# A change to a kernel

A Trainium2 kernel in raw Bass. Each change is traced through the code before it is run; then its result is given, and at the end why.

## The inputs

From the reference program:

~~~python
kernel_name = 'mk_adaln_attn_ffn_d2_seqx_r8_71c9fd'
~~~

The reference program's inputs, by name, type and shape:

~~~text
x: float32 [64, 32, 512]
itok_B_78_3631: int32 [64]
itok_B_0_4: int32 [64]
itok_B_6_15: int32 [64]
itok_B_0_7: int32 [64]
L0_cond_log_dt: float32 [32]
L0_cond_C: float32 [32, 64, 2]
L0_cond_log_A_real: float32 [32, 64]
L0_cond_A_imag: float32 [32, 64]
L0_cond_D: float32 [32]
L0_attn_wq: float32 [512, 6144]
L0_attn_wkv: float32 [512, 8256]
L0_attn_wo: float32 [4096, 512]
L0_cond2_weight: float32 [512, 512]
L0_cond2_bias: float32 [512]
L0_cond2_lora_A: float32 [5, 512, 32]
L0_cond2_lora_B: float32 [512, 32]
L0_ffn_w_gate: float32 [8, 170, 64]
L0_ffn_w_up: float32 [8, 170, 64]
L0_ffn_w_down: float32 [8, 64, 170]
L1_cond_base_weight: float32 [512, 512]
L1_cond_base_bias: float32 [512]
L1_cond_lora_A_w: float32 [32, 16, 512]
L1_cond_lora_B_w: float32 [32, 512, 16]
L1_attn_bv_q: float32 [4, 128]
L1_attn_bv_k: float32 [4, 128]
L1_attn_bv_v: float32 [4, 128]
L1_cond2_W: float32 [512, 512]
L1_cond2_Wr: float32 [8, 512]
L1_cond2_A: float32 [8, 16, 512]
L1_cond2_B: float32 [8, 512, 16]
L1_ffn_W_base: float32 [512, 512]
L1_ffn_b_base: float32 [512]
L1_ffn_W_router: float32 [8, 512]
L1_ffn_b_router: float32 [8]
L1_ffn_lora_A: float32 [8, 512, 16]
L1_ffn_lora_B: float32 [8, 16, 512]
~~~

## The kernel

This version passes the check below. Parts that the changes do not touch are left out, as marked.

~~~python
from contextlib import ExitStack
import numpy as np
import concourse.bass as bass
from concourse import mybir
F32 = mybir.dt.float32
F32R = mybir.dt.float32r
I32 = mybir.dt.int32
U32 = mybir.dt.uint32
ACT = mybir.ActivationFunctionType
ALU = mybir.AluOpType
AX_X = mybir.AxisListType.X
P = 128
BATCH, SEQ, DIM = 64, 32, 512
TOK = BATCH * SEQ
KC = DIM // P
TT = 512
NT = TOK // TT
# ... lines 18 to 29 left out
HID = OCT * OH
HT = -(-HID // P)
HTP = -(-HT // NT) * NT
TERN_DOWN = HTP // NT * DIM // 2
TERN = [(0, HID), (HID, HID), (2 * HID, TERN_DOWN), (2 * HID + TERN_DOWN, TERN_DOWN)]
# ... lines 35 to 62 left out
def constant_table():
# ... lines 64 to 77 left out
    fields = {
# ... lines 79 to 81 left out
        "feature": P * np.arange(KC)[None] + (P - 1 - p)[:, None],
# ... lines 83 to 108 left out
def build_program(nc, t):
    _, CONST = constant_table()
    ctx = ExitStack()
    with ctx:
# ... lines 113 to 124 left out
        def const(name):
            a, b = CONST[name]
            return consts[:, a:b]
# ... lines 128 to 147 left out
        s4d_and_convolution(nc, t, sb, sem, const, consts, resid, psum, kernel_rows, kept, later, y_hi, y_lo, wraw, raw_loaded)
        attention(nc, t, sb, sem, const, mm3, resid, psum, kept, y_hi, y_lo, wraw, raw_loaded)
        attn.close()
        later["ranks_raw"], later["ranks"] = overlaid(ctx, "ranks", [P, 4, TT])
        octonion_ffn(nc, t, sb, sem, overlaid, const, mm3, resid, psum, kept_raw, kept, later)
        layer_one(nc, t, sb, sem, const, mm3, resid, psum, kept_raw, kept, later)
def wait_apart(engine, semaphore, value, passed):
    engine.wait_ge(semaphore, value)
    engine.sem_inc(passed, 1)
def chained(engine, semaphore):
    n = [0]
    def then(ins):
        n[0] += 1
        ins.then_inc(semaphore, 1)
        engine.wait_ge(semaphore, n[0])
    def tt(out, a, b, op):
        then(engine.tensor_tensor(out, a, b, op))
    def ts(out, a, s1, s2, op0, op1=None):
        then(engine.tensor_scalar(out, a, s1, s2, op0, *(() if op1 is None else (op1,))))
    def stt(out, a, s, b, op0, op1):
        then(engine.scalar_tensor_tensor(out=out, in0=a, scalar=s, in1=b, op0=op0, op1=op1))
    return then, tt, ts, stt
def exp_minus_1(then, tt, ts, stt, engine, x, em1, two_k, tmp):
    t0, t1, t2 = tmp
    ts(t0, x, 1.4426950408889634, MAGIC, ALU.mult, ALU.add)
    ts(t0, t0, MAGIC, None, ALU.subtract)
    stt(t1, t0, -LN2_HI, x, ALU.mult, ALU.add)
    stt(t1, t0, -LN2_LO, t1, ALU.mult, ALU.add)
    ts(t0, t0, 127.0, 8388608.0, ALU.add, ALU.mult)
    then(engine.tensor_copy(two_k.bitcast(I32), t0))
    ts(t2, t1, 1 / 40320.0, 1 / 5040.0, ALU.mult, ALU.add)
# ... lines 179 to 182 left out
    ts(t0, two_k, 1.0, None, ALU.subtract)
    tt(em1, t2, t0, ALU.add)
def s4d_and_convolution(nc, t, sb, sem, const, consts, resid, psum, kernel_rows, kept, later, y_hi, y_lo, wraw,
                        raw_loaded):
    ctx = ExitStack()
    with ctx:
# ... lines 189 to 191 left out
        PB, NCB = TT // (KC * BATCH), 4
# ... lines 193 to 198 left out
        lensi = sb(ctx, "lensi", [P, BATCH], I32)
        lens = sb(ctx, "lens", [P, BATCH])
        mask = sb(ctx, "mask", [P, KC, BATCH])
# ... lines 202 to 206 left out
        skip = sb(ctx, "skip", [LI, SEQ * LJ])
# ... lines 208 to 210 left out
        prm_in, params_in, x_in, const_in = (sem(ctx, n) for n in ("prm_in", "params_in", "x_in", "const_in"))
        step, pool_step = sem(ctx, "s4d_step"), sem(ctx, "pool_step")
        small_ready, ct_ready = sem(ctx, "small_ready"), sem(ctx, "ct_ready")
        trig_ready, trig_done = sem(ctx, "trig_ready"), sem(ctx, "trig_done")
        mag_ready, mag_done = sem(ctx, "mag_ready"), sem(ctx, "mag_done")
        factors_ready, kernels_done = sem(ctx, "factors_ready"), sem(ctx, "kernels_done")
# ... lines 217 to 220 left out
        conv_done, bank_free = sem(ctx, "conv_done"), sem(ctx, "bank_free")
# ... lines 222 to 231 left out
        def low_part(it, k, s):
            at = bass.ds(it * (PB * NCB) + (k * PB + s), 1)
# ... lines 234 to 237 left out
        def _(sp):
            sp.dma_start(prm[:], t["s4d"]).then_inc(prm_in, 16)
            sp.dma_start(consts[:], t["consts"]).then_inc(const_in, 16)
            sp.dma_start(skip[:], t["skip"]).then_inc(params_in, 16)
            sp.dma_start(lensi[:], t["lengths"]).then_inc(params_in, 16)
# ... lines 243 to 273 left out
            store_rows(1)
            load_four(HALF // NB - 1)
            sp.wait_ge(rows_stored, 48)
            with sp.Fori(HALF // NB, SEQ // NB) as it:
                load_four(it)
        @block.vector
        def _(dve):
            then, tt, ts, stt = chained(dve, step)
            def per_lag(a, n):
                return a.unsqueeze(2).broadcast_to([P, a.shape[1], n])
            def per_position(a, n=HALF):
                return a.unsqueeze(1).broadcast_to([P, n, a.shape[1]])
            dve.wait_ge(prm_in, 16)
            logs = prm[:, 0:2, :].rearrange("p a h -> p (a h)")
            exp_minus_1(then, tt, ts, stt, dve, logs, sk[:, 0, :], sk[:, 1, :], [sk[:, i, :] for i in (2, 3, 4)])
            ts(sk[:, 0, :], sk[:, 0, :], 1.0, None, ALU.add)
            stt(da, ar, -1.0, dt, ALU.mult, ALU.mult)
            dve.sem_inc(small_ready, 1)
            tt(db, ai, dt, ALU.mult)
            ang, turn = sk[:, 7, :], sk[:, 2, :]
            then(dve.tensor_copy(ang[:, 0:SEQ], db))
            ts(ang[:, SEQ:], db, 0.5, None, ALU.mult)
            ts(turn, ang, 0.15915494309189535, MAGIC, ALU.mult, ALU.add)
            ts(turn, turn, MAGIC, None, ALU.subtract)
            for part in TWO_PI:
                stt(ang, turn, -part, ang, ALU.mult, ALU.add)
            ts(ang, ang, PI_IN, -PI_IN, ALU.min, ALU.max)
            dve.sem_inc(small_ready, 1)
            dve.wait_ge(const_in, 16)
            tt(mag[:], per_lag(da, LI + LJ), per_position(const("lags")[:, LI:], SEQ), ALU.mult)
            dve.sem_inc(mag_ready, 1)
            tt(sk[:, 3, 0:SEQ], ar, ar, ALU.mult)
            tt(sk[:, 4, 0:SEQ], ai, ai, ALU.mult)
            tt(sk[:, 3, 0:SEQ], sk[:, 3, 0:SEQ], sk[:, 4, 0:SEQ], ALU.add)
            then(dve.reciprocal(inv, sk[:, 3, 0:SEQ]))
            dve.sem_inc(small_ready, 1)
            def tables(half, between=None):
                part = slice(half * HALF, (half + 1) * HALF)
                th, tn = theta[:, part, :], turns[:, part, :]
                tt(th, per_lag(db[:, part], NW), per_position(const("lags")), ALU.mult)
                stt(tn, th, 0.15915494309189535, per_position(const("turns")), ALU.mult, ALU.add)
                if between:
                    between()
                ts(tn, tn, MAGIC, MAGIC, ALU.add, ALU.subtract)
                for p in TWO_PI:
                    stt(th, tn, -p, th, ALU.mult, ALU.add)
                tt(th, th, per_position(const("angles")), ALU.add)
                ts(th, th, PI_IN, -PI_IN, ALU.min, ALU.max)
                dve.sem_inc(trig_ready, 1)
            def factors(half):
                part = slice(half * HALF, (half + 1) * HALF)
                dve.wait_ge(trig_done, half + 2)
                tt(right[:, part, :], theta[:, part, 2 * LI:], mag[:, part, LI:], ALU.mult)
                dve.wait_ge(ct_ready, 1)
                lf, tn = left[:, part, :], turns[:, part, 0:LI]
                tt(lf, theta[:, part, 0:LI], per_lag(ctr[:, part], LI), ALU.mult)
                tt(tn, theta[:, part, LI:2 * LI], per_lag(cti[:, part], LI), ALU.mult)
                tt(lf, lf, tn, ALU.add)
                tt(lf, lf, mag[:, part, 0:LI], ALU.mult)
                dve.sem_inc(factors_ready, 1)
            def kernels(half):
                dve.wait_ge(kernels_done, half + 1)
                cols = slice(half * HALF * LJ, (half + 1) * HALF * LJ)
                tt(rows[:, cols], psum[0:LI, 5 + half, :], skip[:, cols], ALU.add)
                dve.sem_inc(rows_ready, 1)
            def mask_turn(it):
                for k in range(NCB):
                    dve.wait_ge(conv_done, it * NCB + (k + 1))
                    dve.wait_ge(ymask_free, it * NCB + (k + 1))
                    dve.tensor_tensor(ymask[:, k % 2, :].rearrange("p (s n) -> p s n", s=PB),
                                      psum[:, k, :].rearrange("p (s n) -> p s n", s=PB),
                                      mask[:].rearrange("p c b -> p (c b)").unsqueeze(1)
                                      .broadcast_to([P, PB, KC * BATCH]), ALU.mult).then_inc(masked, 1)
                    dve.wait_ge(masked, it * NCB + (k + 1))
                    dve.sem_inc(bank_free, 1)
                    if k:
                        second_low(it, k - 1)
                second_low(it, NCB - 1)
            def second_low(it, k):
                dve.wait_ge(y_hi_done, it * (PB * NCB) + (k * PB + PB))
# ... lines 354 to 368 stand in the diff
            then(dve.tensor_reduce(ffn[:, 4:7], base, AX_X, ALU.add, apply_absolute_value=True))
            stt(l1[:, 32:44], l1[:, 20:32], -1.0, l1[:, 20:32], ALU.mult, ALU.max)
            dve.sem_inc(sums_ready, 1)
            ts(l1[:, 44:56], l1[:, 20:32], 0.0, 2.0, ALU.is_ge, ALU.mult)
            ts(l1[:, 44:56], l1[:, 44:56], 1.0, None, ALU.subtract)
            then(dve.tensor_copy(ids[:], ids_i[:]))
            for k in range(2):
                ts(later["label_mask"][:, k, :], ids[:, 0:BATCH], const("labeler")[:, k:k + 1], 0.5, ALU.is_equal, ALU.mult)
            rows_f = ids[:, BATCH:BATCH + BATCH // ABATCH]
            ts(rows_f, rows_f, 0.0, ADA - 1.0, ALU.max, ALU.min)
            ts(rows_f, rows_f, float(AR), const("adapter_rank"), ALU.mult, ALU.add)
            then(dve.tensor_copy(later["rows"][:], rows_f))
            lang = later["lang"][:]
            tt(lang, ids[:, BATCH + BATCH // ABATCH:].unsqueeze(2).broadcast_to([P, TOK // P, NE]),
               const("iota").unsqueeze(1).broadcast_to([P, TOK // P, NE]), ALU.is_equal)
            ts(lang, lang, 5.0, None, ALU.mult)
            with dve.Fori(1, SEQ // (PB * NCB) - 1) as it:
                mask_turn(it)
            dve.wait_ge(sums_done, 2)
            ts(ffn[:, 10:13], psum[:, 4, 0:3], 1.0 / float(OCT * OH * OD), None, ALU.mult)
            ts(ffn[:, 13:16], ffn[:, 10:13], 0.5, None, ALU.mult)
            ts(ffn[:, 16:19], ffn[:, 10:13], -0.5, None, ALU.mult)
            stt(l1[:, 32:44], psum[:, 4, 4:16], 1.0 / P, l1[:, 44:56], ALU.mult, ALU.mult)
            tt(l1[:, 8:12], l1[:, 32:36], l1[:, 36:40], ALU.mult)
            then(dve.tensor_copy(l1[:, 12:16], l1[:, 40:44]))
            mask_turn(SEQ // (PB * NCB) - 1)
        @block.scalar
        def _(act):
            act.wait_ge(small_ready, 2)
            act.activation(sk[:, 8, :], sk[:, 7, :], ACT.Sin).then_inc(trig_done, 1)
            act.wait_ge(mag_ready, 1)
            act.activation(mag[:], mag[:], ACT.Exp).then_inc(mag_done, 1)
            def sines(half):
                part = slice(half * HALF, (half + 1) * HALF)
                act.wait_ge(trig_ready, half + 1)
                act.activation(theta[:, part, :], theta[:, part, :], ACT.Sin).then_inc(trig_done, 1)
            sines(0)
            for p in range(NT):
                act.wait_ge(raw_loaded[p], 16)
                at = slice(p * PIECE, (p + 1) * PIECE)
                act.activation(kept[:, 0, at], wraw[:, at], ACT.Copy).then_inc(w0_hi_done, 1)
            sines(1)
            with act.Fori(0, SEQ // (PB * NCB)) as it:
                for k in range(NCB):
                    act.wait_ge(masked, it * NCB + (k + 1))
                    for s in range(PB):
                        dst = y_hi[:].rearrange("p c (b s) -> p c b s", s=SEQ)[:, :, :, bass.ds(it * (PB * NCB) + (k * PB + s), 1)]
                        act.activation(dst.rearrange("p c b s -> p c (b s)"), ymask[:, k % 2, s * KC * BATCH:(s + 1) * KC * BATCH]
                                       .rearrange("p (c b) -> p c b", c=KC), ACT.Copy).then_inc(y_hi_done, 1)
        @block.gpsimd
        def _(pool):
            then, tt, ts, _ = chained(pool, pool_step)
            def stt(out, a, scalar, other, op0, op1):
                ts(b, a, scalar, None, op0)
                tt(out, b, other, op1)
            pool.wait_ge(small_ready, 1)
            em1, vers, e1r, e1i, cosb, ur, ui, a, b = (sk[:, i, 0:SEQ] for i in range(9, 18))
            exp_minus_1(then, tt, ts, stt, pool, da, em1, vers, [e1r, e1i, cosb])
            pool.wait_ge(trig_done, 1)
            s1, s2 = sk[:, 8, 0:SEQ], sk[:, 8, SEQ:]
            tt(vers, s2, s2, ALU.mult)
            ts(vers, vers, -2.0, None, ALU.mult)
            ts(cosb, vers, 1.0, None, ALU.add)
            tt(e1r, em1, cosb, ALU.mult)
            tt(e1r, e1r, vers, ALU.add)
            ts(e1i, em1, 1.0, None, ALU.add)
            tt(e1i, e1i, s1, ALU.mult)
            tt(ur, cr, e1r, ALU.mult)
            tt(a, ci, e1i, ALU.mult)
            tt(ur, ur, a, ALU.subtract)
            tt(ui, cr, e1i, ALU.mult)
            tt(a, ci, e1r, ALU.mult)
            tt(ui, ui, a, ALU.add)
            pool.wait_ge(small_ready, 3)
            tt(a, ui, ai, ALU.mult)
            tt(b, ur, ar, ALU.mult)
            tt(a, a, b, ALU.subtract)
            tt(a, a, inv, ALU.mult)
            ts(ctr, a, 2.0, None, ALU.mult)
            tt(a, ur, ai, ALU.mult)
# ... lines 449 to 451 left out
            ts(cti, a, -2.0, None, ALU.mult)
            pool.sem_inc(ct_ready, 1)
# ... lines 454 to 457 left out
            pool.sem_inc(ymask_free, 2)
            with pool.Fori(0, SEQ // (PB * NCB)) as it:
                for k in range(NCB):
                    pool.wait_ge(y_hi_done, it * (PB * NCB) + (k * PB + PB - 1))
                    pool.tensor_tensor(*low_part(it, k, 0), ALU.subtract).then_inc(ymask_free, 1)
        @block.tensor
        def _(pe):
            def kernels(half):
                pe.wait_ge(factors_ready, half + 1)
                for h in range(HALF):
                    mm = pe.matmul(psum[0:LI, 5 + half, h * LJ:(h + 1) * LJ], left[:, half * HALF + h, :],
                                   right[:, half * HALF + h, :], start=True, stop=True)
                mm.then_inc(kernels_done, 1)
            def convolve(it):
                for k in range(NCB):
                    pe.wait_ge(bank_free, it * NCB + (k + 1))
                    for s in range(PB):
                        h = k * PB + s
                        pe.wait_ge(hankel_in[h % NB], it * (16 * PB * NCB // NB) + 16 * (h // NB + 1))
                        for d in range(KC):
                            n = KC - d
                            u = resid[:].rearrange("p c (b s) -> p c b s", s=SEQ)[:, 0:n, :, bass.ds(it * (PB * NCB) + h, 1)]
# ... lines 480 to 485 left out
            kernels(0)
            pe.wait_ge(x_in, 16 * KC)
            convolve(0)
            kernels(1)
            with pe.Fori(1, SEQ // (PB * NCB) - 1) as it:
                convolve(it)
            pe.wait_ge(sums_ready, 1)
            pe.matmul(psum[:, 4, 0:3], const("ones"), ffn[:, 4:7], start=True, stop=True).then_inc(sums_done, 1)
            pe.matmul(psum[:, 4, 4:16], const("ones"), l1[:, 32:44], start=True, stop=True).then_inc(sums_done, 1)
            convolve(SEQ // (PB * NCB) - 1)
def attention(nc, t, sb, sem, const, mm3, resid, psum, kept, y_hi, y_lo, wraw, raw_loaded):
# ... lines 497 to 500 left out
    with ctx:
# ... lines 502 to 537 left out
        def _(pool):
            pool.memset(w_hi[1][:, OOFF:].bitcast(F32), 0.0).then_inc(out_cleared, 1)
            pool.memset(w_lo[1][:, OOFF:].bitcast(F32), 0.0).then_inc(out_cleared, 1)
            pool.sem_inc(lo_split, NT)
# ... lines 542 to 550 left out
        def _(act):
# ... lines 552 to 572 left out
            act.sem_inc(hi_split, NT)
            act.sem_inc(proj_free, 3)
# ... lines 575 to 580 left out
        def _(dve):
# ... lines 582 to 592 left out
            def softmax(S):
                n = [0]
                def then(ins):
                    n[0] += 1
                    ins.then_inc(soft_step, 1)
                    dve.wait_ge(soft_step, S * NSOFT + n[0])
                dve.wait_ge(scores_done, S + 1)
                blocks = psum[:, 3:5, :].rearrange("p a (s n) -> p (a s) n", n=P)
                for b in range(P // SEQ):
                    q = slice(b * SEQ, (b + 1) * SEQ)
                    ins = dve.scalar_tensor_tensor(
                        out=sc[q, :, :], in0=blocks[q, :, b * SEQ:(b + 1) * SEQ], scalar=SCALE0,
                        in1=const("causal_add")[q, :].unsqueeze(1).broadcast_to([SEQ, NBK, SEQ]),
# ... lines 606 to 622 left out
            dve.sem_inc(tail_free, 3)
            dve.wait_ge(cleared, 2)
            dve.sem_inc(prob_ready, 1)
# ... lines 626 to 705 left out
def octonion_ffn(nc, t, sb, sem, overlaid, const, mm3, resid, psum, kept_raw, kept, later):
    ctx = ExitStack()
    with ctx:
# ... lines 709 to 724 left out
        tern_in = [sem(ctx, f"tern_in{i}") for i in range(len(TERN))]
        tern_step, tern_ready, signed = sem(ctx, "tern_step"), sem(ctx, "tern_ready"), sem(ctx, "signed")
# ... lines 727 to 731 left out
            sem(ctx, n) for n in ("up_done", "gate_done", "hid_done", "h_hi_done", "h_ready"))
        down_done, down_free = sem(ctx, "down_done"), sem(ctx, "down_free")
        raw_in = sem(ctx, "l1_raw_in")
        passed = sem(ctx, "ffn_passed")
        A_OFF, B_OFF = KC * DIM, KC * DIM + KC * LAB * LR
        LINKS = 2 * len(TERN)
        def c2(off, n=P):
            return c2_hi[:, off:off + n], c2_lo[:, off:off + n]
        def piece(k):
            return work[:, TERN[k][0]:TERN[k][0] + TERN[k][1]]
        def tern_dst(k, tile, up, down):
            if k < 2:
                return up[:, k, bass.ds(tile, 1), :].rearrange("p c n -> p (c n)")
            w = TERN[k][1]
            return down[:, bass.ds(tile * (2 * w) + (k - 2) * w, w)]
        def cols(a, c, tile):
            return a[:, c, bass.ds(tile * TT, TT)]
        s_gate, s_up, s_down = small[:, 10:11], small[:, 11:12], small[:, 12:13]
        with nc.Block() as block:
            @block.sync
            def _(sp):
                def load(tile, k):
                    a, w = TERN[k]
                    sp.dma_start(piece(k), t["oct_w"][bass.ds(tile, 1), :, a:a + w].rearrange("g p n -> (g p) n")
                                 ).then_inc(tern_in[k], 16)
                for k in range(len(TERN)):
                    load(0, k)
                with sp.Fori(1, NT) as tile:
                    for k in range(len(TERN)):
                        sp.wait_ge(tern_ready, tile * len(TERN) + (k + 1 - len(TERN)))
                        load(tile, k)
                sp.wait_ge(z_done, NT * KC)
                raw = kept_raw[:].rearrange("p a n -> p (a n)")
                for a, b in L1_PIECES:
                    sp.dma_start(raw[:, a:b], t["l1_w"][:, a:b]).then_inc(raw_in, 16)
                sp.wait_ge(raw_in, 16 * len(L1_PIECES))
            @block.scalar
            def _(act):
                def x_high(tile):
                    for c in range(KC):
                        wait_apart(act, x_used, tile * KC + (c + 1), passed)
                        act.activation(x_hi[:, c, :], cols(resid, c, tile), ACT.Copy).then_inc(x_hi_done, 1)
                def z_high(tile, c):
                    if c == 0:
                        wait_apart(act, up_done, tile * HT, passed)
                    act.activation(z_hi[:, c, :], cols(zf, c, tile), ACT.Copy).then_inc(z_hi_done, 1)
                def ranks_high(tile):
                    act.wait_ge(masked, tile * 3 + 3)
                    act.activation(rank_hi, rank, ACT.Copy).then_inc(rank_hi_done, 1)
                def save_z(tile):
                    for m in range(KC):
                        wait_apart(act, z_done, tile * KC + (m + 1), passed)
                        act.activation(cols(zf, m, tile), psum[:, 4 + m, :], ACT.Identity,
                                       bias=small[:, m:m + 1]).then_inc(z_saved, 1)
                def hidden(tile, last):
                    for h in range(HT):
                        r = min(P, HID - h * P)
                        act.wait_ge(up_done, tile * HT + (h + 1))
                        act.activation(gate[0:r, h % 2, :], psum[0:r, 2 * (h % 2), :], ACT.Silu,
                                       scale=s_gate[0:r, :]).then_inc(gate_done, 1)
                        if h == HT - 1 and not last:
                            z_high(tile + 1, 0)
                        act.wait_ge(hid_done, tile * HT + (h + 1))
                        act.activation(h_hi[0:r, h % 3, :], hid[0:r, h % 3, :], ACT.Copy).then_inc(h_hi_done, 1)
                    if not last:
                        for c in range(1, KC):
                            z_high(tile + 1, c)
                act.sem_inc(z_saved, KC)
                x_high(0)
                with act.Fori(0, NT - 1) as tile:
                    ranks_high(tile)
                    x_high(tile + 1)
                    save_z(tile)
                ranks_high(NT - 1)
                act.wait_ge(x_used, KC * (NT + 1))
                for c in range(KC):
                    act.activation(z_hi[:, c, :], zf[:, c, 0:TT], ACT.Copy).then_inc(z_hi_done, 1)
                save_z(NT - 1)
                with act.Fori(0, NT - 1) as tile:
                    hidden(tile, False)
# ... lines 812 to 819 stand in the diff
                def z_low(tile, c):
                    dve.wait_ge(z_hi_done, tile * KC + (c + 1))
                    dve.tensor_tensor(cols(z, c, tile), cols(zf, c, tile), z_hi[:, c, :].bitcast(F32),
                                      ALU.subtract).then_inc(z_ready, 1)
                for i in range(2):
                    dve.tensor_copy(fifth_a.rearrange("p (c a r) -> p c a r", c=KC, a=2)[:, :, i, :],
                                    kept[:, i, A_OFF:B_OFF].bitcast(F32).rearrange("p (c r) -> p c r", c=KC)[:, :, P:]
                                    ).then_inc(fifth_ready, 1)
                x_low(0)
                def ternary(tile, k):
                    w = min(k, 2)
                    dve.wait_ge(tern_in[k], tile * 16 + 16)
                    dst = tern_dst(k, tile, up_raw, down_raw)
                    dve.tensor_scalar(dst, piece(k), small[:, 13 + w:14 + w], None, ALU.is_gt).then_inc(tern_step, 1)
                    dve.wait_ge(tern_step, tile * LINKS + (2 * k + 1))
                    dve.scalar_tensor_tensor(out=dst, in0=piece(k), scalar=small[:, 16 + w:17 + w], in1=dst,
                                             op0=ALU.is_lt, op1=ALU.subtract).then_inc(tern_step, 1)
                    dve.wait_ge(tern_step, tile * LINKS + (2 * k + 2))
                    dve.sem_inc(tern_ready, 1)
                def mask_ranks(tile):
                    def mine(k, rows):
                        return label_mask[0:rows, k, bass.ds(tile * BPT, BPT)].unsqueeze(2).broadcast_to([rows, BPT, SEQ])
                    for k, dst, rows in ((0, rank, P), (1, fifth, 2 * LR)):
                        dve.wait_ge(rank_done, tile * 2 + (k + 1))
                        dve.tensor_tensor(dst.rearrange("p (b s) -> p b s", s=SEQ),
                                          psum[0:rows, k, :].rearrange("p (b s) -> p b s", s=SEQ), mine(k, rows),
                                          ALU.mult).then_inc(masked, 1)
                    dve.wait_ge(masked, tile * 3 + 2)
                    dve.tensor_tensor(rank[0:2 * LR, :], rank[0:2 * LR, :], fifth, ALU.add).then_inc(masked, 1)
                    dve.wait_ge(rank_hi_done, tile + 1)
                    dve.tensor_tensor(rank_lo, rank, rank_hi.bitcast(F32), ALU.subtract).then_inc(rank_ready, 1)
                def hidden(tile, last):
                    for h in range(HT):
                        r = min(P, HID - h * P)
                        dve.wait_ge(gate_done, tile * HT + (h + 1))
                        dve.scalar_tensor_tensor(out=hid[0:r, h % 3, :], in0=psum[0:r, 2 * (h % 2) + 1, :],
                                                 scalar=s_up[0:r, :], in1=gate[0:r, h % 2, :],
                                                 op0=ALU.mult, op1=ALU.mult).then_inc(hid_done, 1)
                        dve.wait_ge(h_hi_done, tile * HT + (h + 1))
                        dve.tensor_tensor(h_lo[0:r, h % 3, :], hid[0:r, h % 3, :], h_hi[0:r, h % 3, :].bitcast(F32),
                                          ALU.subtract).then_inc(h_ready, 1)
                    if not last:
                        for c in range(KC):
                            z_low(tile + 1, c)
                    for m in range(KC):
                        dve.wait_ge(down_done, tile * KC + (m + 1))
                        part = cols(resid, m, tile)
                        dve.scalar_tensor_tensor(out=part, in0=psum[:, 4 + m, :], scalar=s_down, in1=part,
# ... lines 868 to 876 stand in the diff
                for c in range(KC):
                    z_low(0, c)
                dve.sem_inc(down_free, KC)
                with dve.Fori(0, NT - 1) as tile:
                    hidden(tile, False)
                hidden(NT - 1, True)
            @block.gpsimd
            def _(pool):
                with pool.Fori(0, NT) as tile:
                    for k in range(len(TERN)):
                        pool.wait_ge(tern_ready, tile * len(TERN) + (k + 1))
                        w = TERN[k][1]
                        src, dst = tern_dst(k, tile, up_raw, down_raw), tern_dst(k, tile, up, down)
                        if k < 2:
                            run, sign = OH, const("sign_up")[:, bass.ds(tile * OCT, OCT)]
                        else:
                            run, sign = OD, const("sign_down")[:, bass.ds(tile * (2 * w // OD) + (k - 2) * (w // OD), w // OD)]
                        pool.tensor_tensor(dst.rearrange("p (k o) -> p k o", o=run),
                                           src.rearrange("p (k o) -> p k o", o=run),
                                           sign.unsqueeze(2).broadcast_to([P, w // run, run]), ALU.mult).then_inc(signed, 1)
                pool.wait_ge(z_done, NT * KC)
                gather_adapters(pool, t, later, 0)
            @block.tensor
            def _(pe):
                pe.sem_inc(x_used, KC)
                pe.wait_ge(fifth_ready, 2)
                with pe.Fori(0, NT) as tile:
                    for c in range(KC):
                        pe.wait_ge(x_ready, tile * KC + (c + 1))
                        x = x_hi[:, c, :], x_lo[:, c, :]
                        mm = mm3(pe, psum[:, 0, :], c2(A_OFF + c * LAB * LR), x, c == 0, c == KC - 1)
                        if c == KC - 1:
                            mm.then_inc(rank_done, 1)
                        for i in range(2):
                            mm = pe.matmul(psum[0:2 * LR, 1, :], fifth_a[:, c * 2 * LR:(c + 1) * 2 * LR], x[i],
                                           start=(c == 0 and i == 0), stop=(c == KC - 1 and i == 1))
                        if c == KC - 1:
                            mm.then_inc(rank_done, 1)
                    for c in range(KC):
                        x = x_hi[:, c, :], x_lo[:, c, :]
                        for m in range(KC):
                            if c == 0:
                                pe.wait_ge(z_saved, tile * KC + (m + 1))
                            mm = mm3(pe, psum[:, 4 + m, :], c2(c * DIM + m * P), x, c == 0, False)
                        mm.then_inc(x_used, 1)
# ... lines 922 to 928 stand in the diff
                        if h >= 2:
                            pe.wait_ge(hid_done, tile * HT + (h - 1))
                        for c in range(KC):
                            if h == 0:
                                pe.wait_ge(z_ready, tile * KC + (c + 1))
                            for w in range(2):
                                out = psum[0:r, 2 * (h % 2) + w, :]
                                wt = up[:, w, c, h * P:h * P + r]
                                pe.matmul(out, wt, z_hi[:, c, :], start=(c == 0), stop=False)
                                mm = pe.matmul(out, wt, cols(z, c, tile), start=False, stop=(c == KC - 1))
                        mm.then_inc(up_done, 1)
                    def down_product(h):
                        r = min(P, HID - h * P)
# ... lines 942 to 947 stand in the diff
                            wt = down[0:r, h * DIM + m * P:h * DIM + (m + 1) * P]
                            pe.matmul(psum[:, 4 + m, :], wt, h_hi[0:r, h % 3, :], start=(h == 0), stop=False)
                            mm = pe.matmul(psum[:, 4 + m, :], wt, h_lo[0:r, h % 3, :], start=False, stop=(h == HT - 1))
                            if h == HT - 1:
                                mm.then_inc(down_done, 1)
                    gate_up(0)
                    gate_up(1)
                    for h in range(2, HT):
                        gate_up(h)
                        down_product(h - 2)
                    down_product(HT - 2)
                    down_product(HT - 1)
def layer_one(nc, t, sb, sem, const, mm3, resid, psum, kept_raw, kept, later):
    NM = 2
    ctx = ExitStack()
    with ctx:
        w_raw = kept_raw[:].rearrange("p a n -> p (a n)")
        w_lo = kept[:].rearrange("p a n -> p (a n)")
        w_hi = sb(ctx, "w1_hi", [P, L1_COLS], F32R)
        x_hi, x_lo = (sb(ctx, n, [P, KC, TT], F32R) for n in ("x1_hi", "x1_lo"))
        r_hi, r_lo = (sb(ctx, n, [P, TT], F32R) for n in ("r_hi", "r_lo"))
        wide = sb(ctx, "wide", [P, KC, TT])
        misc = sb(ctx, "misc", [P, 2, TT])
        rank, gate_T = misc[:, 0, :], misc[:, 1, :]
        bound, tok, att = (sb(ctx, n, [P, KC, TT]) for n in ("bound", "tok", "att"))
        logit_rows = sb(ctx, "logit_rows", [2 * NE, TT])
        routers = sb(ctx, "routers", [P, NM, KC, 2, NE], F32R)
        a_raw, b_raw = later["ranks_raw"][:, 0:AGROUPS, :], later["ranks_raw"][:, AGROUPS:, :]
        a_hi, a_lo, b_hi, b_lo = (sb(ctx, n, [P, AGROUPS, DIM], F32R) for n in ("a_hi", "a_lo", "b_hi", "b_lo"))
        small, lang = later["l1"], later["lang"]
        gat = sb(ctx, "gat", [P, 12, SUBS * NE])
        gat_i = sb(ctx, "gat_i", [P, SUBS * NE], U32)
        spread = sb(ctx, "spread", [P, SUBS, NE, ER])
        l1_hi_done, l1_ready, prep_step = sem(ctx, "l1_hi_done"), sem(ctx, "l1_ready"), sem(ctx, "prep_step")
        l1_pool_ready = sem(ctx, "l1_pool_ready")
        gathered = later["gathered"]
        a_turned, a_hi_done, a_ready = sem(ctx, "a_turned"), sem(ctx, "a_hi_done"), sem(ctx, "a_ready")
        b_hi_done, b_ready = sem(ctx, "b_hi_done"), sem(ctx, "b_ready")
        x_used, x0_ready = sem(ctx, "x1_used"), sem(ctx, "x0_ready")
        x_hi_done, x_ready = sem(ctx, "x1_hi_done"), sem(ctx, "x1_ready")
        rank_done, rank_masked = sem(ctx, "rank1_done"), sem(ctx, "rank_masked")
        r_hi_done, r_ready = sem(ctx, "r_hi_done"), sem(ctx, "r_ready")
        base_done, wide_done, bound_done = sem(ctx, "base_done"), sem(ctx, "wide_done"), sem(ctx, "bound_done")
        wide_free = sem(ctx, "wide_free")
        rows_done, rows_saved = sem(ctx, "rows_done"), sem(ctx, "rows_saved")
        turned, tok_done, s_done, sig_done, att_done = (
            sem(ctx, n) for n in ("turned", "tok_done", "s_done", "sig_done", "att_done"))
        pv_done, resid_done = sem(ctx, "pv1_done"), sem(ctx, "resid_done")
        logits_done, gate_step, e_done = sem(ctx, "logits_done"), sem(ctx, "gate_step"), sem(ctx, "e_done")
        spread_done, gateT_done, gateT_copied = sem(ctx, "spread_done"), sem(ctx, "gateT_done"), sem(ctx, "gateT_copied")
        h_done, gated, g_hi_done, g_ready = (sem(ctx, n) for n in ("h_done", "gated", "g_hi_done", "g_ready"))
        moe_done, c_hi_done, c_ready = sem(ctx, "moe_done"), sem(ctx, "c_hi_done"), sem(ctx, "c_ready")
        out_ready, out_stored = sem(ctx, "out_ready"), sem(ctx, "out_stored")
        act_passed, dve_passed = sem(ctx, "act_passed"), sem(ctx, "dve_passed")
        pe_passed = sem(ctx, "pe_passed")
        def wt(block, off, n=P):
            a = L1_AT[block] + off
            return w_hi[:, a:a + n], w_lo[:, a:a + n]
        def mine(tile, m):
            return resid[:, m, bass.ds(tile * TT, TT)]
        NG, NS = 19, 21
        with nc.Block() as block:
            @block.sync
            def _(sp):
                sp.sem_inc(wide_free, 1)
                with sp.Fori(0, NT) as tile:
                    for m in range(KC):
                        sp.wait_ge(out_ready, tile * KC + (KC + m + 1))
                        sp.dma_start(t["out"][m * P:(m + 1) * P, bass.ds(tile * TT, TT)], wide[:, m, :]).then_inc(out_stored, 16)
                    sp.wait_ge(out_stored, tile * (16 * KC) + 16 * KC)
                    sp.sem_inc(wide_free, 1)
            @block.gpsimd
            def _(pool):
                def low_parts(tile):
                    for c in range(KC):
                        pool.wait_ge(x_hi_done, tile * 2 * KC + (c + 1))
                        pool.tensor_tensor(x_lo[:, c, :], mine(tile, c), x_hi[:, c, :].bitcast(F32),
                                           ALU.subtract).then_inc(x0_ready, 1)
                    pool.wait_ge(b_hi_done, tile + 1)
                    pool.tensor_tensor(b_lo[:], b_raw, b_hi[:].bitcast(F32), ALU.subtract).then_inc(b_ready, 1)
# ... lines 1028 to 1098 left out
            def _(dve):
                def gate_chain(tile, first):
                    k = [0]
                    def then(*several):
                        for ins in several:
                            k[0] += 1
                            ins.then_inc(gate_step, 1)
                        dve.wait_ge(gate_step, tile * (NG + NS) + (first + k[0]))
# ... lines 1107 to 1115 left out
                def top2_gates(tile):
# ... lines 1117 to 1122 left out
                    dve.sem_inc(dve_passed, 1)
                    then(*[dve.max(top[:, s, :], lg[:, s, :]) for s in range(SUBS)])
                    dve.sem_inc(dve_passed, 1)
# ... lines 1126 to 1132 left out
                    tt(then, hot, row(const("iota")), per(g(6)[:, :, 0]), ALU.is_equal)
                    tt(then, gates, hot, per(w1), ALU.mult)
                    tt(then, hot, row(const("iota")), per(g(6)[:, :, 1]), ALU.is_equal)
# ... lines 1136 to 1139 left out
                def sparsemax_gates(tile):
# ... lines 1141 to 1146 left out
                    dve.sem_inc(dve_passed, 1)
# ... lines 1148 to 1153 left out
                    tt(then, alt, srt, row(const("count")), ALU.mult)
                    then(dve.scalar_tensor_tensor(out=sup, in0=alt, scalar=1.0, in1=cum, op0=ALU.add, op1=ALU.is_gt))
                    kz, ts_, tau = gat[:, 2, 0:SUBS], gat[:, 2, SUBS:2 * SUBS], gat[:, 3, 0:SUBS]
                    then(dve.tensor_reduce(kz, sup, AX_X, ALU.add))
                    tt(then, alt, row(const("count")), per(kz), ALU.is_equal)
# ... lines 1159 to 1165 left out
                def mask_att(dve, tile, m):
                    dve.wait_ge(sig_done, tile * KC + (m + 1))
                    dve.tensor_tensor(att[:, m, :].rearrange("p (s n) -> p s n", n=P),
                                      att[:, m, :].rearrange("p (s n) -> p s n", n=P),
                                      const("causal_mul").unsqueeze(1).broadcast_to([P, SUBS, P]),
# ... lines 1171 to 1175 left out
                def x_low(tile, m):
                    dve.wait_ge(x_hi_done, tile * 2 * KC + (KC + m + 1))
                    dve.tensor_tensor(x_lo[:, m, :], mine(tile, m), x_hi[:, m, :].bitcast(F32),
                                      ALU.subtract).then_inc(x_ready, 1)
                dve.sem_inc(out_ready, KC)
# ... lines 1181 to 1186 left out
                def adapter_ranks(tile):
# ... lines 1188 to 1192 left out
                    dve.tensor_tensor(rank.rearrange("p (b s) -> p b s", s=SEQ),
                                      psum[:, 2, :].rearrange("p (b s) -> p b s", s=SEQ),
                                      const("own_batch").unsqueeze(2).broadcast_to([P, BPT, SEQ]),
# ... lines 1196 to 1198 left out
                with dve.Fori(0, NT) as tile:
# ... lines 1200 to 1208 left out
                    for m in range(1, KC):
                        add_attention(tile, m)
                        x_low(tile, m - 1)
                    x_low(tile, KC - 1)
# ... lines 1213 to 1236 left out
            def _(pe):
                def xs(c):
                    return x_hi[:, c, :], x_lo[:, c, :]
                pe.sem_inc(x_used, KC)
                with pe.Fori(0, NT) as tile:
# ... lines 1242 to 1250 left out
                    for g in range(AGROUPS):
                        for c in range(KC):
                            tr = pe.transpose(psum[:, g, c * P:(c + 1) * P], a_raw[:, g, c * P:(c + 1) * P], const("ident"))
# ... lines 1254 to 1274 left out
                    def turn_and_score(m):
# ... lines 1276 to 1279 left out
                        for i in range(SUBS):
                            tr = pe.transpose(psum[:, m % 2, i * P:(i + 1) * P], wide[:, m, i * P:(i + 1) * P], const("ident"))
# ... lines 1282 to 1300 left out
                    for layer, (W, A, B) in enumerate((("W2", "A2", "B2"), ("Wf", "Af", "Bf"))):
# ... lines 1302 to 1324 left out
                        for i in range(SUBS):
                            at = (layer * SUBS + i) * 2 * NE
                            tr = pe.transpose(psum[:, 0, at:at + 2 * NE], logit_rows[:, i * P:(i + 1) * P],
                                              const("ident")[0:2 * NE, 0:2 * NE])
# ... lines 1329 to 1331 left out
                        for i in range(SUBS):
                            tr = pe.transpose(psum[:, 2, i * P:(i + 1) * P], spread[:, i, :, :].rearrange("p e r -> p (e r)"),
                                              const("ident"))
# ... lines 1335 to 1339 left out
def kernel(**inputs):
# ... lines 1341 to 1344 left out
    def chunks(w, width=None):
# ... lines 1346 to 1356 left out
    skip = np.zeros((LI, SEQ, LJ), f32)
# ... lines 1358 to 1372 left out
    c2_w = np.concatenate([chunks(a["L0_cond2_weight"].T), chunks(lora_a), lora_b,
# ... lines 1374 to 1386 left out
    blocks = {
        "Wc": chunks(a["L1_cond_base_weight"].T),
        "W2": chunks(a["L1_cond2_W"].T), "Wf": chunks(a["L1_ffn_W_base"].T),
        "A2": chunks(a["L1_cond2_A"].reshape(NE * ER, DIM).T),
        "B2": a["L1_cond2_B"].transpose(0, 2, 1).reshape(NE * ER, DIM),
        "Af": chunks(a["L1_ffn_lora_A"].transpose(1, 0, 2).reshape(DIM, NE * ER)),
        "Bf": a["L1_ffn_lora_B"].reshape(NE * ER, DIM),
        "R2": chunks(a["L1_cond2_Wr"].T), "Rf": chunks(a["L1_ffn_W_router"].T),
# ... lines 1395 to 1416 left out
~~~

## The check

Each version is built for the chip and then run in the instruction-level simulator with its race detector on. The run must end, and the outputs must be finite and agree with the reference within bounds. A version can fail by a data race, a semaphore race, a deadlock, NaN or inf, wrong values, a read of memory that it has not written, or a refusal by the build. The simulator fills memory that was never written with NaN and refuses most reads of bytes that still belong to an earlier tile.

## Change 1, to the kernel above

~~~diff
--- before.py
+++ after.py
@@ -354,15 +354,15 @@
                 dve.tensor_tensor(*low_part(it, k, PB - 1), ALU.subtract).then_inc(y_lo_done, 1)
                 dve.wait_ge(y_lo_done, it * NCB + (k + 1))
             tables(0)
-            dve.wait_ge(params_in, 32)
-            then(dve.tensor_copy(lens[:], lensi[:]))
-            for c in range(KC):
-                ts(mask[:, c, :], lens[:], const("feature")[:, c:c + 1], None, ALU.is_gt)
             dve.wait_ge(mag_done, 1)
             factors(0)
             dve.sem_inc(bank_free, NCB)
             tables(1, between=lambda: kernels(0))
             factors(1)
+            dve.wait_ge(params_in, 32)
+            then(dve.tensor_copy(lens[:], lensi[:]))
+            for c in range(KC):
+                ts(mask[:, c, :], lens[:], const("feature")[:, c:c + 1], None, ALU.is_gt)
             mask_turn(0)
             kernels(1)
             dve.wait_ge(later_in, 16 * 5)
@@ -812,8 +812,8 @@
                 hidden(NT - 1, True)
             @block.vector
             def _(dve):
-                def x_low(tile):
-                    for c in range(KC):
+                def x_low(tile, chunks=range(KC)):
+                    for c in chunks:
                         dve.wait_ge(x_hi_done, tile * KC + (c + 1))
                         dve.tensor_tensor(x_lo[:, c, :], cols(resid, c, tile),
                                           x_hi[:, c, :].bitcast(F32), ALU.subtract).then_inc(x_ready, 1)
@@ -868,9 +868,11 @@
                                                  op0=ALU.mult, op1=ALU.add).then_inc(down_free, 1)
                 with dve.Fori(0, NT - 1) as tile:
                     mask_ranks(tile)
-                    for k in range(len(TERN)):
+                    for k in range(len(TERN) - 1):
                         ternary(tile, k)
-                    x_low(tile + 1)
+                    x_low(tile + 1, range(KC // 2))
+                    ternary(tile, len(TERN) - 1)
+                    x_low(tile + 1, range(KC // 2, KC))
                 mask_ranks(NT - 1)
                 for k in range(len(TERN)):
                     ternary(NT - 1, k)
@@ -922,7 +924,7 @@
                     pe.wait_ge(rank_ready, tile + 1)
                     for m in range(KC):
                         mm3(pe, psum[:, 4 + m, :], c2(B_OFF + m * P), (rank_hi, rank_lo), False, True).then_inc(z_done, 1)
-                pe.wait_ge(signed, NT * len(TERN))
+                pe.wait_ge(signed, NT * len(TERN) - 2)
                 with pe.Fori(0, NT) as tile:
                     def gate_up(h):
                         r = min(P, HID - h * P)
@@ -942,6 +944,7 @@
                         pe.wait_ge(h_ready, tile * HT + (h + 1))
                         if h == 0:
                             pe.wait_ge(z_saved, KC * (NT + 1))
+                            pe.wait_ge(signed, NT * len(TERN))
                         for m in range(KC):
                             if h == 0:
                                 pe.wait_ge(down_free, tile * KC + (m + 1))
~~~

### Trace

1. Hunks in diff order.
 - Hunk 1, layer 0 vector stream: `dve.wait_ge(params_in, 32)`, the copy `lens` from `lensi`, and the KC writes of `mask` move from after `tables(0)` to after `factors(1)`. Touches `lensi`, `lens`, `mask`, `const("feature")`, semaphores `params_in` and `s4d_step`.
 - Hunk 2, `octonion_ffn` vector stream: `x_low` gains a `chunks` argument. Touches `x_lo`, `x_hi`, `x_hi_done`, `x_ready`.
 - Hunk 3, vector loop: order becomes ternary 0 to 2, x_low chunks 0 and 1, ternary 3, x_low chunks 2 and 3. Touches `tern_in`, `tern_step`, `tern_ready`, `x_ready`.
 - Hunk 4, tensor stream: the wait before the loop drops to `signed >= NT * len(TERN) - 2`.
 - Hunk 5, tensor stream: `down_product` at h == 0 adds `signed >= NT * len(TERN)`.

2. Hunk 1, moved writes and their readers. `mask` is read in `mask_turn`, first at `mask_turn(0)`, which still follows the four `ts(mask[:, c, :], ...)`. Each `ts` goes through `then`, which waits on `step` at its running count, so the writes are complete before `mask_turn(0)`. `lens` is written before it is read, again chained. The `n[0]` counter is a Python count taken in emission order, so moving five instructions renumbers the later ones consistently. `const("feature")` lies in `consts`, covered by `dve.wait_ge(const_in, 16)` before the `mag` product. Those bytes are in order.

3. Hunk 1, the moved wait. `params_in` receives two DMA increments: `sp.dma_start(skip[:], t["skip"]).then_inc(params_in, 16)` and `sp.dma_start(lensi[:], t["lengths"]).then_inc(params_in, 16)`. The wait at 32 therefore guards `skip` as well as `lensi`. Who reads `skip`? `kernels(half)`: `tt(rows[:, cols], psum[0:LI, 5 + half, :], skip[:, cols], ALU.add)`. Its calls are `tables(1, between=lambda: kernels(0))` and `kernels(1)` after `mask_turn(0)`.

4. New order by hand: `tables(0)`; wait `mag_done` 1; `factors(0)`; `sem_inc(bank_free, 4)`; `tables(1)`, whose `between` runs `kernels(0)` after the `stt` on `tn`; `factors(1)`; only then `wait_ge(params_in, 32)`. So `kernels(0)` reads the first half of `skip` before any wait on `params_in`. The old order had the wait ahead of `factors(0)`. `kernels(1)` comes after the wait and is still covered.

5. Could another wait carry the order to the vector engine? Waits executed before `kernels(0)`:
 - `prm_in >= 16`: the DMA of `prm` only.
 - `const_in >= 16`: the DMA of `consts`. The `skip` DMA is issued after it on the same SP queue, so it says nothing about `skip`. The Trainium skill's DMA page (DMA: Bandwidth & Descriptors) states that completion is not FIFO per issuing engine.
 - `mag_done >= 1`: the scalar engine, which waited `small_ready` 2 and `mag_ready` 1, both from the vector engine.
 - `trig_done >= 2`: the scalar engine after `trig_ready` 1, again the vector engine.
 - `ct_ready >= 1`: the gpsimd engine, after `small_ready` and `trig_done`. Its printed waits name no `params_in`; three lines inside that arithmetic (449 to 451) are left out.
 - `kernels_done >= 1`: the tensor engine after `factors_ready` 1. Lines 480 to 485, between the body of `convolve` and `kernels(0)`, are left out; the printed part of that stream has no `params_in`.
 - the chain waits on `s4d_step`: the vector engine's own.
 None of these descends from the `skip` DMA's completion. The SP stream's later waits cannot reach the vector engine before `rows_ready`, which `kernels(0)` itself raises.

6. Consequence. The DMA writing `skip` and the vector read of `skip[:, cols]` are two accesses to the same SBUF bytes with no ordering. In simulated time the load probably lands long before, as `tables(0)` and `factors(0)` are long, so values would likely be right. The race detector judges ordering, not luck, and reports the pair. The wait for `lensi` remains at full 32, so no partial-count trouble arises there.

7. Hunks 2 and 3. With TOK = 64 * 32 = 2048 and TT = 512, NT = 4; len(TERN) = 4, LINKS = 8. In trip tile = 0: ternary k = 0, 1, 2 waits steps 1 to 6; x_low chunks 0, 1 wait `x_hi_done` 5, 6 and raise `x_ready` to 6; ternary 3 waits steps 7, 8; x_low chunks 2, 3 wait 7, 8 and raise `x_ready` to 8. Trip tile = 2 gives steps 17 to 24 and `x_hi_done` 13 to 16. The last tile runs outside the loop as before. Is there a cycle? Ternary 3 needs `tern_in[3]`, which SP loads after the preceding tile's `tern_ready`; x_low 0 and 1 need the scalar engine's `x_high(tile + 1)`, which waits `x_used` and `ranks_high(tile)`. The latter needs `masked`, raised in `mask_ranks(tile)` ahead of all this. No wait points back at ternary 3. Each `x_lo` chunk is overwritten after `x_hi_done`, itself after `x_used`, as in the old sequence.

8. Hunks 4 and 5. The gpsimd stream raises `signed` once per piece, 16 in total. At 14, what is outstanding is the last tile's k = 2 and k = 3, both into `down`. The last `up` write is number 14 (12 + 2). `gate_up` reads only `up`, `z_hi` and `z`. `down` is read in `down_product`, whose first h == 0 call waits 16 before any matmul. Single producer, in-order queue, so the count of 14 names the first fourteen. This part holds.

9. Weighing. The later hunks close by counting. The first hunk removes the only printed order between the `skip` load and `kernels(0)`; it lies at the start of the program, on every schedule, and is met before anything else. Wrong values or NaN would need a slow DMA and are less likely than the detector's report. The forecast is a data race on `skip`, with slight doubt from the left-out lines.

Verdict before the run: it fails with a data race (chance of passing: 4 in 100).

### Result

The version failed with a data race.

~~~text
RaceCondition: Single-core race (core 0)
READ(skip) without proper synchronization with prior op WRITE(skip) that updates params_in to 16, but this READ only waited on params_in >= 0. The prior op is SDMA packets on HWDGE queue of SP (qSPDynamicHW) engines 0,1,2,3,4,5,6,7,8,9,10,11,12,13,14,15 (#2 on engine 0).
Prior Instruction I-54 :  SP DMACopy out=[dt.float32@skip_set:[[1024, 16], [1, 1024]]] in=[dt.float32@in_skip_set:[[1024, 16], [1, 1024]]] queue=qSPDynamicHW mode=Copy oob_is_err=True cce_op=AluOpType.bypass single_packet=False ant_dge_precooked=True  update:S[params_in]+=16
Current Instruction I-294 : DVE TensorTensor wait:S[kernels_done]>=1 out=[dt.float32@rows_set:[[1024, 16], [1, 512]]] in=[dt.float32@psum_set+2560:[[4096, 16], [1, 512]], dt.float32@skip_set:[[1024, 16], [1, 512]]] op=AluOpType.add  update:S[s4d_step]++1
~~~

## Trying a fix

Steps 4 to 6 found this fault. I-54 is the `skip` load, raising `params_in` to 16; I-294 is `kernels(0)`, which waited only on `params_in >= 0`. A repair must put the wait for 32 before `tables(1, ...)`, leaving the mask writes late.

~~~diff
--- before.py
+++ after.py
@@ -358,7 +358,7 @@
             factors(0)
             dve.sem_inc(bank_free, NCB)
+            dve.wait_ge(params_in, 32)
             tables(1, between=lambda: kernels(0))
             factors(1)
-            dve.wait_ge(params_in, 32)
             then(dve.tensor_copy(lens[:], lensi[:]))
             for c in range(KC):
~~~

The full count of 32 covers the `skip` and `lensi` loads, and the wait now precedes both `kernels` calls and the copy into `lens`. SP issues both loads near its start with no printed wait before them, so no deadlock is expected. The remaining risk is a second fault behind the first: with `signed` at 14 the hidden layer starts while gpsimd still reads `down_raw`, and the tile placement there is left out. A pass is likely. Chance of passing: 86 in 100.

The patched version passed the check.

The pass confirms that the count of 32 before `tables(1, ...)` orders both `kernels` calls after the `skip` load; the patched version was not run on a chip. The patch cures the fault and keeps the `lens` and `mask` writes late. The first two operations of `tables(1)` now also follow the loads, which `kernels(0)` does not need. A wait at the head of `kernels(0)` would spare them, so it was too strict to say that a repair must put the wait before `tables(1, ...)`: it has to come before the read of `skip`. No run tested the other hunks alone.

## Why change 1 failed

The rule is from the Trainium skill's page "DMA: Bandwidth & Descriptors": data has landed only once the full increment of its DMA has arrived. Two loads raise `params_in` by 16 each, so a wait for 32, the sum of both, guards both destinations. Before the change the wait stood ahead of `factors(0)` and so covered every read of `skip`.

A chip has the same missing order. A stale read of `skip` there needs a load slower than the work before `kernels(0)`, which is possible; that was not run.

The trace in hindsight. The forecast of a data race on `skip` was right, and steps 3 and 4 decided it. Step 5 rested in part on left-out lines (449 to 451 and 480 to 485); the detector's report settles that no path there carries the order. The recount of steps 7 and 8 holds: NT = 4, LINKS = 8, `signed` reaches 16, and 14 marks the last `up` piece. The lowered `signed` wait, the added one and the split `x_low` remain in the patched version, which passed in the simulator with all of them together.

To carry over. When a wait is moved later with the code it seems to belong to, list every load that increments its semaphore and every reader of each destination, including readers reached through a callback such as `between`, and check that none now comes before the wait, unless some other wait still orders it after the load.
